# A change to a kernel

A Trainium2 kernel in raw Bass. Each change is traced through the code before it is run; then its result is given, and at the end why.

## The inputs

The reference program's inputs, by name, type and shape:

~~~text
x: float32 [1536, 512]
src: int32 [26112]
dst: int32 [26112]
edge_type_2: int32 [26112]
edge_weight: float32 [26112]
L0_gnn_img_feats: float32 [64, 36, 1024]
L0_gnn_Wf: float32 [512, 256]
L0_gnn_bf: float32 [256]
L0_gnn_Wi: float32 [1024, 256]
L0_gnn_bi: float32 [256]
L0_gnn_Wa: float32 [256, 1]
L0_gnn_ba: float32 [1]
L0_gnn_Wn: float32 [512, 512]
L0_gnn_bn: float32 [512]
L0_gnn_Wim: float32 [1024, 512]
L0_gnn_bim: float32 [512]
L0_gnn_Wap: float32 [1024, 512]
L0_gnn_bap: float32 [512]
L1_gnn_basis1: float32 [30, 512, 512]
L1_gnn_att1: float32 [2, 30]
L1_gnn_gate_w1: float32 [2, 512, 1]
L1_gnn_root1: float32 [512, 512]
L1_gnn_bias1: float32 [512]
L1_gnn_basis2: float32 [30, 512, 512]
L1_gnn_att2: float32 [2, 30]
L1_gnn_gate_w2: float32 [2, 512, 1]
L1_gnn_root2: float32 [512, 512]
L1_gnn_bias2: float32 [512]
L2_gnn_W1: float32 [512, 512]
L2_gnn_b1: float32 [512]
L2_gnn_Ws: float32 [4, 512, 512]
L2_gnn_bs: float32 [4, 512]
L2_gnn_eps: float32 [5]
L3_gnn_weight: float32 [512, 512]
L3_gnn_bias: float32 [512]
~~~

## The kernel

This version passes the check below. Parts that the changes do not touch are left out, as marked.

~~~python
import concourse.bass as bass
from concourse import mybir
from contextlib import ExitStack
F32, F16, BF16 = mybir.dt.float32, mybir.dt.float16, mybir.dt.bfloat16
I32 = mybir.dt.int32
ALU, ACT, AX = mybir.AluOpType, mybir.ActivationFunctionType, mybir.AxisListType
P = 128
N, D = 1536, 512
NT = N // P
E = 26112
ET = E // P
EC = ET + 4
ER = ET // 2
W = 16
NW = N // W
STEP = 3
SLOTS = 5
MOST = ET
TW = W * 2 * NT
AWW = W * NT
REL = 4
RING = 3
PAIRS_OF = {0: 2, 1: 4, 2: 4, 3: 2, 4: 2, 5: 2, 6: 2, 7: 2, 8: 0}
V_OF = {1: 0, 3: 1, 4: 2, 5: 3, 6: 4, 7: 5}
NORM_OF = {0: 0, 2: 1, 7: 2, 8: 3}
R_OF = {n: r for r, n in NORM_OF.items()}
BB_COUNT = {3: 2, 4: 2, 5: 3, 6: 3, 7: 4, 8: 4}
MEASURED = (0, 2, 4, 5, 6, 7)
N_SMALL = 7
LO_BY = 4096.0
RG, PJ = 36, 256
FAR = 1000.0
def tick(r, i):
    return NT * r + i + 1
def program(nc, ins, out):
    with ExitStack() as ctx:
        def sb(name, shape, dt):
            return ctx.enter_context(nc.sbuf_tensor(name, shape, dt))
        def sem(name):
            return ctx.enter_context(nc.semaphore(name))
        adj = sb("adj", [P, 3, NT, N], F16)
        hs = sb("hs", [P, 2, 2, NT, D], F16)
        xt = sb("xt", [P, NT, 4, P], F32)
        ident = sb("ident", [P, P], F32)
        ident16 = sb("ident16", [P, P], F16)
        psum = ctx.enter_context(nc.psum_tensor("psum", [P, 8, 512], F32))
        hflat = hs[:, :, :, :, :].rearrange("p a b c d -> p (a b c d)")
        wb = sb("wb", [P, 2, 4, D], F32)
        ua = sb("ua", [P, 2, D], F32)
        vt = sb("vt", [P, D], F32)
        ones = sb("ones", [P, P], BF16)
        img_t = sb("img_t", [P, 8, RG], F32)
        one_pad = sb("one_pad", [P, 64], F32)
        wa = sb("wa", [P, 2], F32)
        bcols = sb("bcols", [P, 2, 4], F32)
        pbias = sb("pbias", [P, 2, RG], F32)
        bcol = sb("bcol", [P, 8], F32)
        norm2 = sb("norm2", [P, NT], F32)
        sm = sb("sm", [P, 2, NT], F32)
        sml = sb("sml", [P, 2, 8], F32)
        lnst = sb("lnst", [P, 2, 12], F32)
        last_st = sb("last_st", [P, 12], F32)
        scl = sb("scl", [P, 9], F32)
        wsum = sb("wsum", [P, 2, 4], F32)
        scl_i = sb("scl_i", [P, 2], I32)
        epsc = sb("epsc", [P, 8], F32)
        gates = sb("gates", [P, 2, NT, 2], F32)
        attv = sb("attv", [P, 2, 2], F32)
        attc = sb("attc", [P, 2, 2], F32)
        attm = sb("attm", [P, 4], F32)
        attw = sb("attw", [P, 2, 33], F32)
        def part(buf, byte, shape, dt=F32):
            n = 1
            for d in shape:
                n *= d
            v = buf[:, byte // 2:(byte + n * 4) // 2].bitcast(dt)
            if len(shape) == 1:
                return v
            names = "abcd"[:len(shape)]
            return v.rearrange(f"p ({' '.join(names)}) -> p {' '.join(names)}", **{k: n_ for k, n_ in zip(names, shape)})
        H1 = 2 * NT * D * 2
        wt = part(hflat, 0, [4, D])
        wbm = part(hflat, 8192, [4, D])
        wi = part(hflat, 16384, [8, PJ])
        wn_t = part(hflat, 16384, [4, D])
        x_first = part(hflat, H1, [NT, D])
        proj = part(hflat, H1, [2, N])
        att_t = proj[:, 0, :]
        logit_t = proj[:, 1, :]
        g2 = part(hflat, H1 + 18432, [D])
        g_t = part(hflat, H1 + 20480, [4, RG])
        att = part(hflat, H1 + 22528, [NT, RG])
        first_st = part(hflat, H1 + 24256, [5, NT])
        moments = first_st[:, 0:2, :].rearrange("p a t -> p (a t)").rearrange("p (t a) -> p t a", a=2)
        img = ua[:, :, :].rearrange("p a n -> p (a n)")
        wf = wb[:, 0, :, 0:PJ]
        X_GROUPS = ((0, 4), (4, 7), (7, NT))
        X_ORDER = (9, 10, 11, 0, 1, 2, 3, 4, 5, 6, 7, 8)
        def x_group(i):
            return 0 if i < 4 else 1 if i < 7 else 2
        adj_flat = [adj[:, m, :, :].rearrange("p j n -> p (j n)") for m in range(3)]
        LOGIT = (2, 3, 7)
        LOTS = 3 * 9
        second = part(adj_flat[2], 0, [4, 512])
        halves_at = [[part(adj_flat[2], 8192, [4, 512])], [part(hflat, H1 + 12288, [3, 512]), part(adj_flat[2], 16384, [1, 512])]]
        def first_of(n, g):
            return halves_at[n % 2][0][:, g, :] if n % 2 == 0 or g < 3 else halves_at[1][1][:, 0, :]
        squares_in = adj_flat[2][:, 16 * D:18 * D].bitcast(BF16).rearrange("p (c n) -> p c n", c=2)
        squares4 = img.bitcast(BF16).rearrange("p (c n) -> p c n", c=4)
        wim = part(adj_flat[2], 18432, [8, D])
        wb_top = part(adj_flat[2], 18432 + 4096, [4, D])
        bap = part(adj_flat[2], 34816, [D])
        TS_HALF = 18432 // 2
        base = {0: (adj_flat[2], 18432), 1: (adj_flat[0], 8192), 2: (hflat, H1)}
        kit_of = [0, 1, 1, 2, 2, 2, 2, 2, 2]
        kits = {}
        for k, (buf, at0) in base.items():
            kits[k] = dict(xin=part(buf, at0, [2, D]), bb=part(buf, at0 + 4096, [2, D]),
                           mt=part(buf, at0 + 8192, [2, 4, P]), yb=part(buf, at0 + 12288, [2, D]))
        root = part(adj_flat[0], 0, [4, D])
        gate_rows = [part(adj_flat[2], 8192, [2, D]), part(adj_flat[0], 24576, [2, D])]
        gate_terms = [part(adj_flat[2], 0, [2, 2, D]), part(adj_flat[0], 28672, [2, 2, D])]
        def squares_of(r):
            v = ua[:, :, :] if r - 1 in NORM_OF else kits[kit_of[r - 1]]["yb"]
            return v.bitcast(BF16)[:, :, 0:D]
        sup = part(hflat, 0, [NT, D])
        aw = part(adj[:, 1:3, :, :].rearrange("p m j n -> p (m j n)"), 0, [NT, N])
        xs_dram = [nc.dram_tensor(f"x{k}_scratch", [N, D], F32, kind="Internal").ap() for k in range(3)]
        as_dram = nc.dram_tensor("as_scratch", [P, NT * N], F16, kind="Internal").ap()
        ts_dram = nc.dram_tensor("ts_scratch", [P, NT * N], F16, kind="Internal").ap()
        wc_dram = [nc.dram_tensor(f"comb{k}_scratch", [8, P, D], F32, kind="Internal").ap() for k in range(2)]
        aw_dram = nc.dram_tensor("aw_scratch", [P, NT, N], F32, kind="Internal").ap()
        flat = hs[:, :, :, :, :].rearrange("p a b c d -> p (a b c d)")
        at = 0
        def lay(n, dt, shape_str=None, **kw):
            nonlocal at
            size = n * (2 if dt in (F16, BF16) else 4) // 2
            v = flat[:, at:at + size]
            at += size
            if dt != F16:
                v = v.bitcast(dt)
            return v.rearrange(shape_str, **kw) if shape_str else v
        erow_i = lay(4 * 256, I32, "p (a e) -> p a e", a=4)
        erow = lay(4 * 256, F32, "p (a e) -> p a e", a=4)
        ecol = lay(4 * EC, F32, "p (a t) -> p a t", a=4)
        krel = lay(2 * 2 * EC, F32, "p (b a t) -> p b a t", b=2, a=2)
        iota_s = lay(REL * TW, F16)
        SLOT = P + TW // 2 + AWW
        pairs = [lay(2 * SLOT, F32, "p (k x) -> p k x", k=2)]
        looped = lay(SLOT, F32)
        basis = [flat[:, 0:4 * D * 2].bitcast(F32), lay(4 * D, F32)]
        for m in (1, 2):
            basis.append(adj[:, m, NT - 3:NT, :].rearrange("p j n -> p (j n)")[:, 0:4 * D * 2].bitcast(F32))
        FAR_CHUNKS = 52
        def basis_of(n):
            return (n + 1) % 4 if n < FAR_CHUNKS else (n + 1) % 2
        def nth_of(n):
            return len([m for m in range(n + 1) if basis_of(m) == basis_of(n)])
        def follower(n):
            return min([m for m in range(n + 1, 64) if basis_of(m) == basis_of(n)], default=None)
        aw_stage = xt[:, :, :, :].rearrange("p a b d -> p (a b d)")[:, 0:2 * NT * P].rearrange("p (k j d) -> p k j d", k=2, j=NT)
        span = lay(2 * 2 * NW, F32, "p (f h w) -> p f h w", f=2, h=2)
        spant = lay(2 * NW, F32, "p (h w) -> p h w", h=2)
        trange = lay(4, F32)
        win16 = lay(NW, F32)
        tileno = lay(4, F32)
        wcol = lay(8, F32)
        wrow = lay(4 * NW, F32, "p (a w) -> p a w", a=4)
        wrow_i = lay(4 * NW, I32, "p (a w) -> p a w", a=4)
        pick = lay(P, F32)
        rest = xt[:, :, :, :].rearrange("p a b d -> p (a b d)")[:, 2 * NT * P:]
        aw_row = rest[:, 0:N]
        erow_d = rest[:, N:N + 256]
        pairs.append(rest[:, N + 256:N + 256 + 2 * SLOT].rearrange("p (k x) -> p k x", k=2))
        onehots_at = [pairs[0][:, 0, :], pairs[0][:, 1, :], pairs[1][:, 0, :], pairs[1][:, 1, :], looped]
        onehot_s = [v[:, 0:P] for v in onehots_at]
        onehot_s16 = [v.bitcast(BF16).rearrange("p (s h) -> p h s", h=2)[:, 1, :] for v in onehot_s]
        onehot_t = [v[:, P:P + TW // 2].bitcast(F16) for v in onehots_at]
        onehot_w = [v[:, P + TW // 2:P + TW // 2 + AWW] for v in onehots_at]
        LOOPED = SLOTS - 1
        def static_slots(w):
            return 2 * (w % 2), 2 * (w % 2) + 1
        spare = wb[:, :, :, :].rearrange("p a b n -> p (a b n)")[:, 2 * NT * P:2 * NT * P + 2 * D].rearrange("p (k n) -> p k n", k=2)
        mixed = [ua[:, 0, :], ua[:, 1, :], spare[:, 0, :], spare[:, 1, :]]
        typed = wb[:, :, :, :].rearrange("p a b n -> p (a b n)").bitcast(F16)[:, 0:2 * 2 * NT * P].rearrange("p (k m j d) -> p k m j d", k=2, m=2, j=NT)
        assert 2 * at <= H1 + 7 * 2048
        c_ready = sem("c_ready")
        edges_in = sem("edges_in")
        side_ps, side_out = sem("side_ps"), sem("side_out")
        erow_ready = sem("erow_ready")
        ecol_ps = sem("ecol_ps")
        keys_ready = sem("keys_ready")
        span_ready = sem("span_ready")
        spant_ps = sem("spant_ps")
        wcol_ready = sem("wcol_ready")
        wrow_ps = sem("wrow_ps")
        ranges_ready = sem("ranges_ready")
        onehot_ready = [sem(f"onehot_ready{k}") for k in range(SLOTS)]
        onehot_free = [sem(f"onehot_free{k}") for k in range(SLOTS)]
        krel_ready = sem("krel_ready")
        win_free = [sem(f"win_free{b}") for b in range(RING)]
        typed_summed = sem("typed_summed")
        row_out = sem("row_out")
        dve_done = sem("dve_done")
        weights = {k: sem("in_" + k) for k in ("wf", "wi", "img", "wim", "small", "wn", "wt", "wbm", "bap", "ts_a", "ts_b", "ts_in", "root", "l1a", "l1b", "aw", "att", "as_out", "as_in")}
        gin_in = [sem(f"gin_in{k}") for k in range(6)]
        bias_in = {}
        x_in = [sem(f"x_in{k}") for k in range(NT // 3)]
        tiny = sem("tiny_ready")
        U_BANK = (2, 3, 6)
        x_ps, x_cp, x_sq = sem("x_ps"), sem("x_cp"), sem("x_sq")
        proj_ps, proj_cp = sem("proj_ps"), sem("proj_cp")
        imgt_ps, imgt_cp, ip_ps, pb_ready = sem("imgt_ps"), sem("imgt_cp"), sem("ip_ps"), sem("pbias_ready")
        ip_cp, ipt_ps, g_ps, g_cp = sem("ip_cp"), sem("ipt_ps"), sem("g_ps"), sem("g_cp")
        first_ready, second_ready, first_scaled, halves_ready, halves_used = [sem(x) for x in (
            "first_ready", "second_ready", "first_scaled", "halves_ready", "halves_used")]
        squared = sem("squared")
        wnt_ps, wnt_cp, fold_ps, fold_cp = sem("wn_turned_ps"), sem("wn_turned"), sem("folded_ps"), sem("folded")
        ct_ps, ct_ready = sem("ct_ps"), sem("ct_ready")
        lt_ready, ln_ps, logit_ready, exp_ready, att_ready, att_ps, att_cp = [sem(x) for x in (
            "logit_t_ready", "logit_ps", "logit_ready", "exp_ready", "att_ready", "att_ps", "att_t_ready")]
        gt_ps, gt_ready, g2_ps, g2_ready = sem("gt_ps"), sem("gt_ready"), sem("g2_ps"), sem("g2_ready")
# ... lines 223 to 230 left out
        t_ps, t_cp = sem("t_ps"), sem("t_cp")
# ... lines 232 to 236 left out
        gate_rows_in = [sem(f"gate_rows_in{l}") for l in range(2)]
        gate_terms_ready, gate_summed = sem("gate_terms_ready"), sem("gate_summed")
        lsm_neg, lsm_exp = sem("lsm_negmax"), sem("lsm_lnsum")
        basis_in = [sem(f"basis_in{k}") for k in range(4)]
# ... lines 241 to 245 left out
        FOLD_BANK = (4, 5, 6)
        U0_BANK = (4, 5, 6, 1)
        PROJ_BANK = (0, 4, 0)
        STD_GROUPS = ((0, 8), (8, 9), (9, 10), (10, 11), (11, 12))
        STD_AT = (0, 5, 7, 9, 11)
        NORMAL_AT = {8: (0,), 10: (1,), 11: (2, 3)}
        GATES_SOON = {9: (2,), 10: (5, 6), 11: (8,)}
        GATES_MID = {9: (3, 4), 10: (7,), 11: (9,)}
        GATES_END = {8: (0, 1)}
        BACK_FIRST = {9: 2, 10: 5, 11: 8}
        BACK_LAST = {8: (0, 1), 9: (3, 4), 10: (6, 7), 11: (9,)}
        def std_tick(n, i):
            return len(STD_GROUPS) + tick(n - 1, i)
        def group_of(i):
            return [k for k, (a, b) in enumerate(STD_GROUPS) if a <= i < b][0]
        block = ctx.enter_context(nc.Block())
        BLOCKS = N // P
        PER = P // W
        CH = 2 * 32
# ... lines 265 to 279 left out
        def evicted(w):
            return win_free[w % RING], w // RING + 2
        def staged_again(s):
            return lot_of[("turn", s - 2, 5)] + 1
        def leaves(n):
            kind, a, q = side[n]
            return kind == "turn" or q % 2 == 1
        def bank_of(n):
            kind, a, q = side[n]
            if kind == "basis":
                return 7
            return 6 + q % 2 if a == BLOCKS - 1 else 6
        def side_copied(n):
            return len([m for m in range(n + 1) if leaves(m)])
        def last_in_bank(n):
            return max([m for m in range(n) if leaves(m) and bank_of(m) == bank_of(n)], default=None)
# ... lines 296 to 298 left out
        FIRST_BITS, STEPS_BITS = ET.bit_length(), MOST.bit_length()
        PACKED = ((NW * MOST) << (FIRST_BITS + STEPS_BITS)) + (ET << STEPS_BITS) + MOST
        def unpack(v):
            why = "packed from values within these bounds"
            return (nc.s_assert_within((v >> STEPS_BITS) & ((1 << FIRST_BITS) - 1), 0, ET - 1, skip_runtime_bounds_check_because=why),
                    nc.s_assert_within(v & ((1 << STEPS_BITS) - 1), 1, MOST, skip_runtime_bounds_check_because=why),
                    nc.s_assert_within(v >> (FIRST_BITS + STEPS_BITS), 0, NW * MOST, skip_runtime_bounds_check_because=why))
        @block.sync
        def _(sp):
# ... lines 308 to 310 left out
            def load_chunk(n):
                l, c = n // (CH // 2), n % (CH // 2)
                c = c // 2 + 16 * (c % 2)
                sp.dma_start(basis[basis_of(n)][0:120, :], bases[l][:, c * (4 * D):(c + 1) * (4 * D)]).then_inc(basis_in[basis_of(n)], 16)
# ... lines 315 to 330 left out
            FIRST_SMALL = 8
            def x_load(g):
                a, b = X_GROUPS[g]
                sp.dma_start(x_first[:, a:b, :], ins["x"][P * a:P * b, :].rearrange("(k p) d -> p k d", p=P)).then_inc(x_in[g], 16)
# ... lines 335 to 340 left out
                    to, of = small[n - FIRST_SMALL]
                    sp.dma_start(to, of, allow_slow_non_contiguous=True).then_inc(weights["small"], 16)
                if follower(n):
                    sp.wait_ge(side_ps, lot + 1)
                    load_chunk(follower(n))
                    if follower(n) == CH - 1:
                        x_load(2)
                if c % 2 == 0:
                    continue
                sp.wait_ge(side_out, side_copied(lot))
                m = n // 2
                for q in range(4):
                    sp.dma_start(combs[l][q, c // 2, :, :], mixed[m % 4][32 * q:32 * q + 16, :]).then_inc(comb_out[m % 4], 16)
            sp.wait_ge(side_ps, len(side) - 5)
            def x_tile(src, i):
                return src[P * i:P * i + P, :]
            x_load(0)
            x_load(1)
            sp.wait_ge(side_ps, len(side))
            sp.wait_ge(typed_summed, BLOCKS)
            sp.dma_start(wf, ins["L0_gnn_Wf"].rearrange("(k p) n -> p k n", p=P)).then_inc(weights["wf"], 16)
            for k in range(4):
                sp.wait_ge(comb_out[k], 64 * 9)
            sp.dma_start(img[0:RG, :], ins["L0_gnn_img_feats"][0]).then_inc(weights["img"], 16)
            sp.dma_start(wi, ins["L0_gnn_Wi"].rearrange("(k p) n -> p k n", p=P)).then_inc(weights["wi"], 16)
            sp.dma_start(wb[:, 1, :, :], ins["L0_gnn_Wn"].rearrange("(k p) n -> p k n", p=P)).then_inc(weights["wn"], 16)
            sp.wait_ge(side_out, side_copied(len(side) - 1))
            sp.dma_start(ts_dram[:, 0:TS_HALF], adj_flat[2][:, 0:TS_HALF]).then_inc(weights["ts_a"], 16)
            wap = ins["L0_gnn_Wap"].rearrange("(h k p) n -> h p k n", h=2, p=P)
            sp.dma_start(wt, wap[0]).then_inc(weights["wt"], 16)
            sp.dma_start(ts_dram[:, TS_HALF:], adj_flat[2][:, TS_HALF:]).then_inc(weights["ts_b"], 16)
            sp.wait_ge(weights["ts_b"], 16)
            sp.dma_start(wim, ins["L0_gnn_Wim"].rearrange("(k p) n -> p k n", p=P)).then_inc(weights["wim"], 16)
            sp.dma_start(wbm, wap[1]).then_inc(weights["wbm"], 16)
            sp.dma_start(bap[0:RG, :], ins["L0_gnn_bap"].unsqueeze(0).broadcast_to([RG, D])).then_inc(weights["bap"], 16)
            def bias(slot, k, of):
                sp.dma_start(kits[k]["bb"][:, slot, :], of.unsqueeze(0).broadcast_to([P, D])).then_inc(bb_in[slot], 16)
            def norm_tiles(n, k, src, dst, early=None, late=None):
                for i in range(NT + 2):
                    if i == 2 and early:
                        early()
                    if i < NT:
                        if i >= 2:
                            sp.wait_ge(var_ready, tick(n, i - 2))
                        sp.dma_start(kits[k]["xin"][:, i % 2, :], x_tile(src, i)).then_inc(res_in[i % 2], 16)
                    if i == NT + 1 and late:
                        late()
                    if i >= 2:
                        sp.wait_ge(y_ready, tick(n, i - 2))
                        sp.dma_start(x_tile(dst, i - 2), kits[k]["yb"][:, i % 2, :]).then_inc(y_out[i % 2], 16)
            def relation(l, t):
                sp.dma_start(wb[:, t, :, :], wc_dram[l][4 * t:4 * t + 4].rearrange("j p o -> p j o")).then_inc(weights["l1" + "ab"[l]], 16)
            def roots(l):
                sp.dma_start(root, ins[f"L1_gnn_root{l + 1}"].rearrange("(k p) n -> p k n", p=P)).then_inc(weights["root"], 16)
            def first_load(i):
                if i >= 2:
                    sp.wait_ge(var_ready, i - 1)
                sp.dma_start(kits[0]["xin"][:, i % 2, :], x_tile(ins["x"], i)).then_inc(res_in[i % 2], 16)
            def first_store(i):
                sp.wait_ge(y_ready, tick(0, i))
                sp.dma_start(x_tile(xs_dram[0], i), kits[0]["yb"][:, i % 2, :]).then_inc(y_out[i % 2], 16)
            def gin_weights(l):
                r = 3 + l
                w_in = ins["L2_gnn_W1"] if l == 0 else ins["L2_gnn_Ws"][l - 1]
                sp.dma_start(wb[:, r % 2, :, :], w_in.rearrange("(k p) n -> p k n", p=P)).then_inc(gin_in[l], 16)
            def gin_bias(l):
                bias((3 + l) % 2, 2, ins["L2_gnn_b1"] if l == 0 else ins["L2_gnn_bs"][l - 1])
            sp.wait_ge(g_ps, 1)
            first_load(0)
            first_load(1)
            sp.wait_ge(wnt_ps, 4)
            relation(0, 1)
            sp.wait_ge(u_ps, tick(0, NT - 1))
            relation(0, 0)
            sp.dma_start(as_dram, adj_flat[0]).then_inc(weights["as_out"], 16)
            def gate_load(l):
                sp.dma_start(gate_rows[l], ins[f"L1_gnn_gate_w{l + 1}"].rearrange("r d o -> o r d").broadcast_to([P, 2, D])).then_inc(gate_rows_in[l], 16)
            for i in range(2, 10):
                first_load(i)
            sp.wait_ge(halves_used, LOTS)
            gate_load(0)
            first_store(0)
            first_store(1)
            first_load(10)
            for i in range(2, 5):
                first_store(i)
            first_load(11)
            for i in range(5, 9):
                first_store(i)
            sp.wait_ge(acc_ps, tick(0, NT - 1))
            sp.wait_ge(weights["as_out"], 16)
            roots(0)
            for l in range(2):
                bias(l, 1, ins[f"L1_gnn_bias{l + 1}"])
            gate_load(1)
            for i in range(9, NT):
                first_store(i)
            for k in range(2):
                sp.wait_ge(y_out[k], 16 * 6)
            sp.wait_ge(t_ps, tick(0, NT - 1))
            sp.wait_ge(gate_summed, NT)
            sp.dma_start(adj_flat[2], ts_dram).then_inc(weights["ts_in"], 16)
            sp.wait_ge(u_ps, tick(1, NT - 1))
            for t in range(2):
                relation(1, t)
            sp.wait_ge(o_ps, tick(1, NT - 1))
            roots(1)
            sp.wait_ge(u_ps, tick(2, NT - 1))
            gin_weights(0)
            def gin_biases():
                sp.wait_ge(acc_ps, tick(2, NT - 1))
                gin_bias(0)
                gin_bias(1)
            norm_tiles(1, 1, xs_dram[0], xs_dram[1], late=gin_biases)
            gin_weights(1)
            for k in range(2):
                sp.wait_ge(y_out[k], 16 * 12)
            sp.wait_ge(t_ps, tick(2, NT - 1))
            sp.dma_start(adj_flat[0], as_dram).then_inc(weights["as_in"], 16)
            sp.dma_start(aw, aw_dram).then_inc(weights["aw"], 16)
            for l in range(2, 5):
                sp.wait_ge(u_ps, tick(1 + l, NT - 1))
                gin_weights(l)
                sp.wait_ge(u_lo, tick(1 + l, NT - 1))
                gin_bias(l)
            sp.wait_ge(u_ps, tick(6, NT - 1))
            sp.dma_start(wb[:, 0, :, :], ins["L3_gnn_weight"].rearrange("(k p) n -> p k n", p=P)).then_inc(gin_in[5], 16)
            sp.wait_ge(u_lo, tick(6, NT - 1))
            bias(0, 2, ins["L3_gnn_bias"])
            norm_tiles(2, 2, xs_dram[1], xs_dram[2])
            norm_tiles(3, 2, xs_dram[2], out)
            for k in range(2):
                sp.wait_ge(y_out[k], 16 * 6 * 4)
        @block.gpsimd
        def _(pool):
            pool.memset(ident[:], 0.0).then_inc(c_ready, 1)
            pool.wait_ge(c_ready, 1)
            pool.affine_select(out=ident[:], in_=ident[:], compare_op=ALU.not_equal, fill=1.0, base=0,
                               pattern=[[-1, P]], channel_multiplier=1).then_inc(c_ready, 1)
            pool.wait_ge(c_ready, 2)
            pool.tensor_copy(pick[0:30, 0:120].rearrange("p (b j) -> p b j", j=4), ident[0:30, 0:30].unsqueeze(2).broadcast_to([30, 30, 4])).then_inc(picked, 1)
            pool.iota(win16, [[W, NW]], base=0, channel_multiplier=0,
                      allow_small_or_imprecise_dtypes=True).then_inc(c_ready, 1)
            pool.iota(tileno[:, 0:2], [[1, 2]], base=1, channel_multiplier=2,
                      allow_small_or_imprecise_dtypes=True).then_inc(c_ready, 1)
            pool.iota(tileno[:, 2:4], [[-1, 2]], base=int(FAR), channel_multiplier=-2,
                      allow_small_or_imprecise_dtypes=True).then_inc(c_ready, 1)
            pool.memset(attw[:], 0.0).then_inc(c_ready, 1)
            pool.iota(iota_s, [[1, REL * TW]], base=0, channel_multiplier=0,
                      allow_small_or_imprecise_dtypes=True).then_inc(c_ready, 1)
            pool.tensor_copy(ident16[:], ident[:])
            pool.memset(ones[:], 1.0)
            pool.memset(one_pad[:, 0:31], 0.0)
            pool.memset(one_pad[:, 31:32], 1.0)
            pool.memset(one_pad[:, 32:64], 0.0)
            pool.memset(bcol[:, 5:6], 1e-5).then_inc(c_ready, 1)
            for k in range(SLOTS):
                pool.sem_inc(onehot_free[k], 1)
            for k in range(4):
                pool.sem_inc(comb_out[k], 64)
            for b in range(RING):
                pool.sem_inc(win_free[b], 1)
            pool.sem_inc(row_out, 16)
            pool.wait_ge(keys_ready, 1)
            for a in range(2):
                x = pool.tensor_copy(krel[:, 0, a, :], ecol[:, 1 + a, :])
            x.then_inc(krel_ready, 1)
            pool.wait_ge(krel_ready, 1)
            for a, by in ((0, REL * TW), (1, REL * AWW)):
                x = pool.tensor_scalar(krel[:, 1, a, :], krel[:, 0, a, :], float(-by), None, ALU.add)
            x.then_inc(krel_ready, 1)
            n_all = 0
            for r in range(8):
                pool.wait_ge(w2_col, r + 1)
                if r:
                    pool.wait_ge(scale_ready, r)
                pool.partition_all_reduce(scl[:, 3:4], scl[:, 8:9], P, bass.bass_isa.ReduceOp.add).then_inc(w2_all, 1)
                if r in MEASURED:
                    n_all += 1
                    pool.wait_ge(r2_col, n_all)
                    pool.partition_all_reduce(scl[:, 5:6], scl[:, 4:5], P, bass.bass_isa.ReduceOp.max).then_inc(r2_all, 1)
        @block.vector
        def _(dve):
            n_dve = [0]
            def step(ins_):
                n_dve[0] += 1
                ins_.then_inc(dve_done, 1)
                dve.wait_ge(dve_done, n_dve[0])
            dve.wait_ge(edges_in, 64)
            dve.tensor_scalar(erow_i[0:ER, 3, :], erow_i[0:ER, 0, :], P - 1, None, ALU.bitwise_and)
            dve.tensor_copy(erow_d[0:ER, :], erow_i[0:ER, 1, :])
            step(dve.tensor_scalar(erow_i[0:ER, 0, :], erow_i[0:ER, 0, :], 7, None, ALU.logical_shift_right))
            dve.tensor_copy(erow[0:ER, 0, :], erow_i[0:ER, 3, :])
            dve.tensor_scalar(erow[0:ER, 1, :], erow_i[0:ER, 2, :], 0.0, float(NT), ALU.not_equal, ALU.mult)
            step(dve.tensor_copy(erow[0:ER, 2, :], erow_i[0:ER, 0, :]))
            step(dve.tensor_tensor(erow[0:ER, 1, :], erow[0:ER, 1, :], erow[0:ER, 2, :], ALU.add))
            dve.scalar_tensor_tensor(erow[0:ER, 1, :], erow_d[0:ER, :], float(2 * NT), erow[0:ER, 1, :], ALU.mult, ALU.add)
            dve.scalar_tensor_tensor(erow[0:ER, 2, :], erow_d[0:ER, :], float(NT), erow[0:ER, 2, :], ALU.mult, ALU.add).then_inc(erow_ready, 1)
            dst2 = erow_d[0:ER, :].rearrange("p (h e) -> p h e", h=2)
            dve.tensor_reduce(trange[0:ER, 0:2], dst2, AX.X, ALU.min)
            step(dve.tensor_reduce(trange[0:ER, 2:4], dst2, AX.X, ALU.max))
# ... lines 542 to 591 left out
            def window(w):
                return dve.value_load(wrow_i[0:1, 0, w:w + 1], min_val=0, max_val=PACKED)
            def sum_types(s):
                for k in range(RING):
                    dve.wait_ge(*evicted(PER * s + PER - 1 - k))
                dve.tensor_tensor(adj[:, 0, :, P * s:P * s + P], typed[:, s % 2, 0, :, :], typed[:, s % 2, 1, :, :], ALU.add).then_inc(typed_summed, 1)
            dve.wait_ge(c_ready, 7)
            def sources(w, t):
                dve.tensor_tensor(pairs[w % 2][:, :, 0:P], iota_s[:, 0:P].unsqueeze(1).broadcast_to([P, 2, P]),
                                  ecol[:, 0, bass.ds(t, 2)].unsqueeze(2).broadcast_to([P, 2, P]), ALU.is_equal)
            def source(k, t):
                dve.tensor_scalar(onehot_s[k], iota_s[:, 0:P], ecol[:, 0, bass.ds(t, 1)], None, ALU.is_equal)
            def keys(k, t, n, u):
                dve.tensor_scalar(onehot_t[k], iota_s[:, TW * u:TW * u + TW], krel[:, n % 2, 0, bass.ds(t, 1)], None, ALU.is_equal)
                dve.tensor_scalar(onehot_w[k], iota_s[:, AWW * u:AWW * u + AWW], krel[:, n % 2, 1, bass.ds(t, 1)],
                                  ecol[:, 3, bass.ds(t, 1)], ALU.is_equal, ALU.mult).then_inc(onehot_ready[k], 1)
# ... lines 608 to 636 left out
            def projected(c):
                for h in range(2):
                    dve.wait_ge(proj_ps, 2 * c + h + 1)
                    dve.tensor_copy(proj[:, h, 512 * c:512 * c + 512], psum[:, PROJ_BANK[c] + h, :]).then_inc(proj_cp, 1)
            def wn_turned(ks):
                for q in ks:
                    dve.wait_ge(wnt_ps, q + 1)
                    dve.tensor_copy(wn_t[:, q, :], psum[:, 6 + q % 2, :]).then_inc(wnt_cp, 1)
# ... lines 645 to 661 left out
            def squares_through(r):
                return sum(PAIRS_OF[q] for q in range(r + 1))
            def weight_sum(r):
                dve.wait_ge(sq_ready, squares_through(r))
                if r:
                    dve.wait_ge(w2_all, r)
                dve.tensor_reduce(scl[:, 8:9], wsum[:, r % 2, 0:PAIRS_OF[r]], AX.X, ALU.add).then_inc(w2_col, 1)
            def next_weight_sum(i, r):
                if i == 10 and r < 8:
                    weight_sum(r)
# ... lines 672 to 695 left out
            def norm_end(n, i, k, st, y):
                kit = kits[k]
                dve.wait_ge(std_ready, std_tick(n, i))
                step(dve.reciprocal(st[:, 9:10], st[:, 8:9]))
                if tick(n, i) > 2:
                    t = NT * n + i
                    dve.wait_ge(y_out[i % 2], 16 * (t // 2))
                if n < 3 and i >= 2:
                    dve.wait_ge(t_ps, tick(R_OF[n], i - 2))
                dve.tensor_scalar(kit["yb"][:, i % 2, :], y, st[:, 6:7], st[:, 9:10], ALU.subtract, ALU.mult).then_inc(y_ready, 1)
                dve.wait_ge(y_ready, tick(n, i))
            kit = kits[0]
            n_halves = [0]
            def softmax_turn(c):
                dve.wait_ge(halves_used, 9 * c + 9)
                dve.tensor_scalar(logit_t[:, 512 * c:512 * c + 512], psum[:, LOGIT[c], :], bcol[:, 4:5], None, ALU.add).then_inc(lt_ready, 1)
            def softmax_shift(c):
                dve.wait_ge(ln_ps, c + 1)
                logits = psum[:, LOGIT[c], :].rearrange("p (i g c) -> p i g c", i=4, g=4)[:, :, :, 0:9]
                step(dve.tensor_reduce(sm[:, 0, 4 * c:4 * c + 4], logits, AX.XY, ALU.max))
                for g in range(4):
                    x = dve.tensor_tensor(att[:, 4 * c:4 * c + 4, 9 * g:9 * g + 9], logits[:, :, g, :], sm[:, 0, 4 * c:4 * c + 4].unsqueeze(2).broadcast_to([P, 4, 9]), ALU.subtract)
                x.then_inc(logit_ready, 1)
            def softmax_end(c):
                mine = att[:, 4 * c:4 * c + 4, :]
                dve.wait_ge(exp_ready, c + 1)
                step(dve.tensor_reduce(sm[:, 1, 4 * c:4 * c + 4], mine, AX.X, ALU.add))
                step(dve.reciprocal(sm[:, 1, 4 * c:4 * c + 4], sm[:, 1, 4 * c:4 * c + 4]))
                dve.tensor_tensor(mine, mine, sm[:, 1, 4 * c:4 * c + 4].unsqueeze(2).broadcast_to([P, 4, RG]), ALU.mult).then_inc(att_ready, 1)
            def softmax_back(c):
                dve.wait_ge(att_ps, c + 1)
                dve.tensor_copy(att_t[0:RG, 512 * c:512 * c + 512], psum[0:RG, LOGIT[c], :]).then_inc(att_cp, 1)
            def halves():
                n = n_halves[0]
                if n == LOTS:
                    return
                n_halves[0] += 1
# ... lines 733 to 739 left out
                for v in halves_at[n % 2]:
                    groups = v.shape[1]
                    x = dve.scalar_tensor_tensor(v, second[:, g:g + groups, :], wa[:, 1:2], v, ALU.mult, ALU.add)
                    g += groups
                x.then_inc(halves_ready, 1)
                if n == 9:
                    softmax_turn(0)
# ... lines 747 to 750 left out
            def folded(f):
                dve.wait_ge(fold_ps, f + 1)
                to = wb[:, 0, f, :] if f < 4 else wb_top[:, f - 4, :]
                x = dve.tensor_copy(to, psum[:, FOLD_BANK[f % 3], :])
                x.then_inc(fold_cp, 1)
                if f < 4:
                    dve.wait_ge(fold_cp, f + 1)
                    dve.tensor_tensor(squares4[:, f, :], to, to, ALU.mult).then_inc(squared, 1)
# ... lines 759 to 804 left out
            def gate_products(l, i):
                if i == 0:
                    dve.wait_ge(gate_rows_in[l], 16)
                row = kits[0]["yb"][:, i % 2, :] if l == 0 else ua[:, i % 2, :]
                if l == 0:
                    dve.wait_ge(y_ready, tick(0, i))
                else:
                    dve.wait_ge(relu_ready, tick(0, i))
                if i >= 2:
                    dve.wait_ge(gate_summed, tick(l, i - 2))
                dve.tensor_tensor(gate_terms[l][:, i % 2, :, :], row.unsqueeze(1).broadcast_to([P, 2, D]), gate_rows[l], ALU.mult).then_inc(gate_terms_ready, 1)
            def normal(k):
                a, b = STD_GROUPS[k]
                dve.wait_ge(std_ready, k + 1)
                step(dve.reciprocal(first_st[:, 3, a:b], first_st[:, 2, a:b]))
                dve.scalar_tensor_tensor(first_st[:, 4, a:b], moments[:, a:b, 0], -1.0, first_st[:, 3, a:b], ALU.mult, ALU.mult).then_inc(norm_ready, 1)
# ... lines 821 to 861 left out
            def layernorm(n, i, k, y):
                st = lnst[:, i % 2, :]
                step(dve.bn_stats(st[:, 0:6], y))
                dve.bn_aggr(st[:, 6:8], st[:, 0:6]).then_inc(var_ready, 1)
                norm_end(n, i, k, st, y)
# ... lines 867 to 906 left out
            def own(i):
                return xt[:, i, :, :].rearrange("p k n -> p (k n)")
            def log_softmax_end(i):
                v, st = kit["yb"][:, i % 2, :], lnst[:, i % 2, :]
                dve.wait_ge(lsm_exp, i + 1)
                step(dve.tensor_tensor(sml[:, i % 2, 3:4], sml[:, i % 2, 0:1], sml[:, i % 2, 2:3], ALU.subtract))
                dve.wait_ge(res_in[i % 2], 16 * ((2 * NT + i) // 2 + 1))
                dve.wait_ge(y_out[i % 2], 16 * ((2 * NT + i) // 2))
                if i >= 2:
                    dve.wait_ge(t_ps, tick(7, i - 2))
                step(dve.scalar_tensor_tensor(v, ua[:, i % 2, :], sml[:, i % 2, 3:4], kit["xin"][:, i % 2, :], ALU.add, ALU.add))
                step(dve.bn_stats(st[:, 0:6], v))
                dve.bn_aggr(st[:, 6:8], st[:, 0:6]).then_inc(var_ready, 1)
            def normed(i):
                v, st = kit["yb"][:, i % 2, :], lnst[:, i % 2, :]
                dve.wait_ge(std_ready, std_tick(2, i))
                step(dve.tensor_scalar(st[:, 10:11], st[:, 7:8], 1e-5, st[:, 9:10], ALU.add, ALU.mult))
                step(dve.tensor_scalar(st[:, 10:11], st[:, 10:11], st[:, 9:10], -0.5, ALU.mult, ALU.mult))
                step(dve.tensor_scalar(st[:, 9:10], st[:, 10:11], 1.5, st[:, 9:10], ALU.add, ALU.mult))
                dve.tensor_scalar(v, v, st[:, 6:7], st[:, 9:10], ALU.subtract, ALU.mult).then_inc(y_ready, 1)
# ... lines 927 to 979 left out
                dve.bn_aggr(st[:, 6:8], last_st[:, :]).then_inc(var_ready, 1)
                norm_end(3, i, 2, st, vt[:, :])
        @block.scalar
        def _(act):
            for l in range(2):
                act.dma_start(attv[0:30, l, :], ins[f"L1_gnn_att{l + 1}"].rearrange("t b -> b t"), allow_slow_non_contiguous=True).then_inc(weights["att"], 16)
            act.wait_ge(ranges_ready, 1)
            def side_lot(n, kind, a, q):
                if not leaves(n):
                    return
                bank = psum[:, bank_of(n), :]
                act.wait_ge(side_ps, n + 1)
                if kind == "basis":
                    m = (a * (CH // 2) + q) // 2
                    act.wait_ge(comb_out[m % 4], 64 * (m // 4 + 1))
                    act.activation(mixed[m % 4], bank, ACT.Copy).then_inc(side_out, 1)
                elif q == 1:
                    for t in range(2):
                        x = act.activation(adj[:, 1 + t, a, (1 - t) * 1024:(1 - t) * 1024 + 512],
                                           bank.bitcast(F16)[:, t * 512:t * 512 + 512], ACT.Copy)
                    x.then_inc(side_out, 1)
                elif q < 3:
                    act.activation(adj[:, 1 + q // 2, a, q // 2 * 512:q // 2 * 512 + 1024],
                                   bank.bitcast(F16), ACT.Copy).then_inc(side_out, 1)
                else:
                    if q == 3:
                        act.wait_ge(row_out, 16 * (a + 1))
                    act.activation(aw_row[:, 512 * (q - 3):512 * (q - 2)], bank, ACT.Copy).then_inc(side_out, 1)
                    if q == 5:
                        act.wait_ge(side_out, side_copied(n))
                        act.dma_start(aw_dram[:, a, :], aw_row).then_inc(row_out, 16)
            def move_keys(n):
                act.wait_ge(krel_ready, n)
                for a, by in ((0, REL * TW), (1, REL * AWW)):
                    x = act.activation(krel[:, n % 2, a, :], krel[:, (n - 1) % 2, a, :], ACT.Copy, bias=float(-by))
                x.then_inc(krel_ready, 1)
            following = act.value_load(wrow_i[0:1, 2, 0:1], min_val=1, max_val=NW * MOST)
            for w in range(NW):
                s, u, b = w // PER, w % PER, w % RING
                through = following
                if w + 1 < NW:
                    following = act.value_load(wrow_i[0:1, 2, w + 1:w + 2], min_val=1, max_val=NW * MOST)
                if u == 0 and s >= 2:
                    act.wait_ge(side_ps, staged_again(s))
                    act.wait_ge(typed_summed, s - 1)
                act.wait_ge(onehot_free[LOOPED], through + 1)
                act.activation(typed[:, s % 2, :, :, W * u:W * u + W],
                               win[b][:, 0, 0:TW].rearrange("p (d m j) -> p m j d", d=W, m=2), ACT.Copy)
                act.activation(aw_stage[:, s % 2, :, W * u:W * u + W],
                               win[b][:, 1, 0:AWW].rearrange("p (d j) -> p j d", d=W), ACT.Copy).then_inc(win_free[b], 1)
                if w % REL == REL - 1 and w // REL + 2 < NW // REL:
                    move_keys(w // REL + 2)
                for lot in by_window[w]:
                    side_lot(*lot)
            n_act = [0]
            def step(ins_):
                n_act[0] += 1
                ins_.then_inc(act_done, 1)
                act.wait_ge(act_done, n_act[0])
            for n, i in enumerate(X_ORDER):
                act.wait_ge(x_in[x_group(i)], 16)
                if n:
                    act.wait_ge(x_sq, n)
                act.activation(vt[:, :], x_first[:, i, :], ACT.Square, accum_out=norm2[:, i:i + 1]).then_inc(x_sq, 1)
            n_sq = [PAIRS_OF[0]]
            def square_sums(r, slot, c, squares):
                act.wait_ge(sq_ready, n_sq[0])
                n_sq[0] += 1
                k = 2 * slot + c // 2 if r < 3 else c // 2
                act.activation(squares, wb[:, slot, c:c + 2, :], ACT.Square, accum_out=wsum[:, r % 2, k:k + 1]).then_inc(sq_ready, 1)
            def softmax_exp(c):
                act.wait_ge(logit_ready, c + 1)
                act.activation(att[:, 4 * c:4 * c + 4, :], att[:, 4 * c:4 * c + 4, :], ACT.Exp).then_inc(exp_ready, 1)
            def next_square_sums(r, i):
                k = i - 5
                if 0 <= k < PAIRS_OF[r]:
                    if k == 0:
                        act.wait_ge(weights["l1" + "ab"[r - 1]] if r < 3 else gin_in[r - 3], 32 if r < 3 else 16)
                    square_sums(r, k // 2 if r < 3 else r % 2, 2 * (k % 2), squares_of(r))
            act.wait_ge(pb_ready, 1)
            act.wait_ge(weights["ts_a"], 16)
            for n in range(LOTS):
                c, a = divmod(n, 9)
                if a == 0:
                    act.wait_ge(proj_cp, 2 * c + 2)
                if n >= 2:
                    act.wait_ge(halves_used, n - 1)
                for g in range(4):
                    x = act.activation(first_of(n, g), proj[:, 0, 512 * c:512 * c + 512], ACT.Tanh, bias=pbias[:, 0, 9 * g + a:9 * g + a + 1])
                x.then_inc(first_ready, 1)
                if n == 11:
                    softmax_exp(0)
                if n:
                    act.wait_ge(halves_ready, n)
                for g in range(4):
                    x = act.activation(second[:, g, :], proj[:, 1, 512 * c:512 * c + 512], ACT.Tanh, bias=pbias[:, 1, 9 * g + a:9 * g + a + 1])
                x.then_inc(second_ready, 1)
                if n == 19:
                    softmax_exp(1)
            softmax_exp(2)
            act.wait_ge(halves_used, LOTS)
            act.wait_ge(weights["l1a"], 32)
            for t in range(2):
                for c in (0, 2):
                    square_sums(1, t, c, squares_in)
            def gate_sums(l, i):
                act.wait_ge(gate_terms_ready, tick(l, i))
                for t in range(2):
                    x = act.activation(gate_terms[l][:, i % 2, t, :], gate_terms[l][:, i % 2, t, :], ACT.Copy, accum_out=gates[:, 0, i, t:t + 1])
                x.then_inc(gate_summed, 1)
            def gate_ends(l):
                act.wait_ge(gate_summed, tick(l, NT - 1))
                act.activation(gates[:, 0, :, :], gates[:, 0, :, :], ACT.Sigmoid).then_inc(gate_sig, 1)
            def first_std(k):
                a, b = STD_GROUPS[k]
                act.wait_ge(var_ready, b)
                act.activation(first_st[:, 2, a:b], moments[:, a:b, 1], ACT.Sqrt, bias=bcol[:, 5:6]).then_inc(std_ready, 1)
            for i in range(NT + 1):
                if i < NT:
                    if i in STD_AT:
                        first_std(STD_AT.index(i))
                    act.wait_ge(norm_ready, group_of(i) + 1)
                    if i >= 2:
                        act.wait_ge(y_out[i % 2], 16 * (i // 2))
                        act.wait_ge(t_ps, tick(0, i - 2))
                        act.wait_ge(gate_terms_ready, tick(0, i - 2))
                    act.activation(kits[0]["yb"][:, i % 2, :], xt[:, i, :, :].rearrange("p k n -> p (k n)"), ACT.Identity,
                                   bias=first_st[:, 4, i:i + 1], scale=first_st[:, 3, i:i + 1]).then_inc(y_ready, 1)
                if i == NT:
                    gate_sums(0, NT - 1)
                    gate_ends(0)
                if i:
                    j = i - 1
                    act.wait_ge(t_ps, tick(0, j))
                    act.wait_ge(y_ready, tick(0, j))
                    act.activation(xt[:, j, :, :].rearrange("p k n -> p (k n)"), psum[:, 6 + j % 2, :], ACT.Copy).then_inc(t_cp, 1)
                    if j < NT - 1:
                        gate_sums(0, j)
            def transposed(r, i):
                act.wait_ge(t_ps, tick(r, i))
                act.activation(xt[:, i, :, :].rearrange("p k n -> p (k n)"), psum[:, 7, :], ACT.Copy).then_inc(t_cp, 1)
                next_square_sums(r + 1, i)
            def std(n, i):
                act.wait_ge(var_ready, tick(n, i))
                act.activation(lnst[:, i % 2, 8:9], lnst[:, i % 2, 7:8], ACT.Sqrt, bias=bcol[:, 5:6]).then_inc(std_ready, 1)
            def rstd(i):
                st = lnst[:, i % 2, :]
                act.wait_ge(var_ready, tick(2, i))
                step(act.activation(st[:, 8:9], st[:, 7:8], ACT.Ln, bias=bcol[:, 5:6]))
                act.activation(st[:, 9:10], st[:, 8:9], ACT.Exp, scale=-0.5).then_inc(std_ready, 1)
            def relu(r, i):
                act.wait_ge(acc_read, tick(r, i))
                act.activation(ua[:, i % 2, :], ua[:, i % 2, :], ACT.Relu).then_inc(relu_ready, 1)
                act.wait_ge(relu_ready, tick(V_OF[r], i))
                act.activation(kits[kit_of[r]]["mt"][:, i % 2, :, :].rearrange("p k n -> p (k n)"), ua[:, i % 2, :], ACT.Square,
                               accum_out=norm2[:, i:i + 1]).then_inc(v_ready, 1)
            def u_hi_tile(r, i):
                if r < 8 and i == 0:
                    act.wait_ge(scale_ready, 1 + r)
                act.wait_ge(u_ps, tick(r, i))
                if r < 8:
                    act.activation(hs[:, 0, 0, i, :], psum[:, U_BANK[i % 3], :], ACT.Copy, scale=scl[:, 0:1]).then_inc(u_hi, 1)
                else:
                    act.activation(sup[:, i, :], psum[:, U_BANK[i % 3], :], ACT.Copy).then_inc(u_hi, 1)
            SOON = 2
            for l in range(2):
                r = 1 + l
                act.wait_ge(gate_ready, l + 1)
                for i in range(NT):
                    act.wait_ge(u_ps, tick(r, i))
                    for t in range(2):
                        x = act.activation(hs[:, t, 0, i, :], psum[:, 2 + 2 * (i % 2) + t, :], ACT.Copy, scale=gates[:, 1, i, t:t + 1])
                    x.then_inc(u_hi, 1)
                for i in range(NT + 1):
                    if l == 0:
                        if i < NT:
                            relu(r, i)
                        else:
                            gate_sums(1, NT - 1)
                            gate_ends(1)
                    elif i < NT:
                        std(1, i)
                    else:
                        for soon in range(SOON):
                            u_hi_tile(3, soon)
                    if i:
                        transposed(r, i - 1)
                        if l == 0 and i < NT:
                            gate_sums(1, i - 1)
            for l in range(5):
                r = 3 + l
                for i in range(SOON, NT):
                    u_hi_tile(r, i)
                if l == 4:
                    act.preload_act_table_set("natural_log_exp_and_others")
                for i in range(NT):
                    if l < 4:
                        relu(r, i)
                        if i:
                            transposed(r, i - 1)
                        continue
# ... lines 1181 to 1205 left out
        def _(pe):
# ... lines 1207 to 1250 left out
            X_SOON = 2
            def x_turn(n):
                i = X_ORDER[n]
                pe.wait_ge(x_in[x_group(i)], 16)
                if n >= 4:
                    pe.wait_ge(x_cp, n - 3)
                for k in range(4):
                    x = pe.transpose(psum[:, 4 + n % 4, P * k:P * k + P], x_first[:, i, P * k:P * k + P], ident[:])
                x.then_inc(x_ps, 1)
            def window(w):
                return pe.value_load(wrow_i[0:1, 0, w:w + 1], min_val=0, max_val=PACKED)
            def counts(b, k, first):
                pe.matmul(win[b][:, 0, 0:TW], onehot_s16[k], onehot_t[k], start=first, stop=True, skip_group_check=True)
                pe.matmul(win[b][:, 1, 0:AWW], onehot_s[k], onehot_w[k], start=first, stop=True, skip_group_check=True).then_inc(onehot_free[k], 1)
# ... lines 1265 to 1283 left out
            def image_turned():
                pe.wait_ge(weights["img"], 16)
                for k in range(8):
                    x = pe.transpose(psum[:, 2, RG * k:RG * k + RG], img[0:RG, P * k:P * k + P], ident[0:RG, 0:RG])
                x.then_inc(imgt_ps, 1)
            def projected(c):
                pe.wait_ge(x_cp, NT if c else 7)
                if c == 2:
                    pe.wait_ge(proj_cp, 2)
                for h in range(2):
                    for k in range(4):
                        x = pe.matmul(psum[:, PROJ_BANK[c] + h, :].rearrange("p (a n) -> p a n", a=4), wf[:, k, P * h:P * h + P], xt[:, 4 * c:4 * c + 4, k, :], start=k == 0, stop=k == 3)
                    x.then_inc(proj_ps, 1)
                    if c == 0 and h == 0:
                        image_turned()
            def wn_turned(ks):
                for q in ks:
                    if q >= 2:
                        pe.wait_ge(wnt_cp, q - 1)
                    for k in range(4):
                        x = pe.transpose(psum[:, 6 + q % 2, P * k:P * k + P], wb[:, 1, k, P * q:P * q + P], ident[:])
                    x.then_inc(wnt_ps, 1)
# ... lines 1306 to 1323 left out
            def rows(bank, i, w, first=True, last=True):
                for k in range(4):
                    x = pe.matmul(psum[:, bank, :], xt[:, i, k, :], w[:, k, :], start=first and k == 0, stop=last and k == 3)
                return x
# ... lines 1328 to 1343 left out
            def back(i):
                for k in range(4):
                    x = pe.transpose(psum[:, 7, P * k:P * k + P], src_t(i)[:, P * k:P * k + P], ident[:])
                return x
# ... lines 1348 to 1365 left out
            def softmax_turn(c):
                pe.wait_ge(lt_ready, c + 1)
                for k in range(4):
                    x = pe.transpose(psum[:, LOGIT[c], P * k:P * k + P], logit_t[:, 512 * c + P * k:512 * c + P * k + P], ident[:])
                x.then_inc(ln_ps, 1)
            def softmax_back(c):
                pe.wait_ge(att_ready, c + 1)
                for k in range(4):
                    x = pe.transpose(psum[0:RG, LOGIT[c], P * k:P * k + P], att[:, 4 * c + k, :], ident[:])
                x.then_inc(att_ps, 1)
            def dots():
                n = n_dots[0]
                if n == LOTS:
                    return
                n_dots[0] += 1
                c, a = divmod(n, 9)
                if n == 9:
                    pe.wait_ge(pb_ready, 1)
                pe.wait_ge(halves_ready, n + 1)
                for g in range(4):
                    x = pe.matmul(psum[32 * g:32 * g + 32, LOGIT[c], :], one_pad[:, 31 - a:63 - a], first_of(n, g), start=a == 0, stop=a == 8)
                x.then_inc(halves_used, 1)
                if n == 9:
                    softmax_turn(0)
                if n == 18:
                    softmax_turn(1)
            def folded(f):
                if f >= 3:
                    pe.wait_ge(fold_cp, f - 2)
                w = wt if f < 4 else wbm
                for k in range(4):
                    x = pe.matmul(psum[:, FOLD_BANK[f % 3], :], wn_t[:, k, P * (f % 4):P * (f % 4) + P], w[:, k, :], start=k == 0, stop=k == 3)
                x.then_inc(fold_ps, 1)
# ... lines 1399 to 1450 left out
            def turned_back(j):
                pe.wait_ge(y_ready, tick(0, j))
                if j >= 2:
                    pe.wait_ge(t_cp, tick(0, j - 2))
                for k in range(4):
                    x = pe.transpose(psum[:, 6 + j % 2, P * k:P * k + P], kits[0]["yb"][:, j % 2, P * k:P * k + P], ident[:])
                x.then_inc(t_ps, 1)
# ... lines 1458 to 1538 left out
def kernel(**inputs):
# ... lines 1540 to 1544 left out
    for name, a in inputs.items():
        a = np.ascontiguousarray(a)
        arrays[f"in_{name}"] = a
        aps[name] = nc.dram_tensor(f"in_{name}", a.shape, mybir.dt.from_np(a.dtype), kind="ExternalInput").ap()
    out = nc.dram_tensor("out", [N, D], F32, kind="ExternalOutput").ap()
# ... lines 1550 to 1553 left out
~~~

## The check

Each version is built for the chip and then run in the instruction-level simulator with its race detector on. The run must end, and the outputs must be finite and agree with the reference within bounds. A version can fail by a data race, a semaphore race, a deadlock, NaN or inf, wrong values, a read of memory that it has not written, or a refusal by the build. The simulator fills memory that was never written with NaN and refuses most reads of bytes that still belong to an earlier tile.

## Change 1, to the kernel above

~~~diff
--- before.py
+++ after.py
@@ -105,7 +105,7 @@
         halves_at = [[part(adj_flat[2], 8192, [4, 512])], [part(hflat, H1 + 12288, [3, 512]), part(adj_flat[2], 16384, [1, 512])]]
         def first_of(n, g):
             return halves_at[n % 2][0][:, g, :] if n % 2 == 0 or g < 3 else halves_at[1][1][:, 0, :]
-        squares_in = adj_flat[2][:, 16 * D:18 * D].bitcast(BF16).rearrange("p (c n) -> p c n", c=2)
+        squares_in = adj_flat[2][:, 0:2 * D].bitcast(BF16).rearrange("p (c n) -> p c n", c=2)
         squares4 = img.bitcast(BF16).rearrange("p (c n) -> p c n", c=4)
         wim = part(adj_flat[2], 18432, [8, D])
         wb_top = part(adj_flat[2], 18432 + 4096, [4, D])
@@ -118,8 +118,8 @@
             kits[k] = dict(xin=part(buf, at0, [2, D]), bb=part(buf, at0 + 4096, [2, D]),
                            mt=part(buf, at0 + 8192, [2, 4, P]), yb=part(buf, at0 + 12288, [2, D]))
         root = part(adj_flat[0], 0, [4, D])
-        gate_rows = [part(adj_flat[2], 8192, [2, D]), part(adj_flat[0], 24576, [2, D])]
-        gate_terms = [part(adj_flat[2], 0, [2, 2, D]), part(adj_flat[0], 28672, [2, 2, D])]
+        gate_rows = [part(hflat, H1 + 14336, [2, D]), part(adj_flat[0], 24576, [2, D])]
+        gate_terms = [part(hflat, H1 + 6144, [2, 2, D]), part(adj_flat[0], 28672, [2, 2, D])]
         def squares_of(r):
             v = ua[:, :, :] if r - 1 in NORM_OF else kits[kit_of[r - 1]]["yb"]
             return v.bitcast(BF16)[:, :, 0:D]
@@ -438,7 +438,7 @@
             for k in range(2):
                 sp.wait_ge(y_out[k], 16 * 6)
             sp.wait_ge(t_ps, tick(0, NT - 1))
-            sp.wait_ge(gate_summed, NT)
+            sp.wait_ge(gate_terms_ready, NT)
             sp.dma_start(adj_flat[2], ts_dram).then_inc(weights["ts_in"], 16)
             sp.wait_ge(u_ps, tick(1, NT - 1))
             for t in range(2):
@@ -1077,7 +1077,7 @@
                 if n == 19:
                     softmax_exp(1)
             softmax_exp(2)
-            act.wait_ge(halves_used, LOTS)
+            act.wait_ge(halves_ready, LOTS)
             act.wait_ge(weights["l1a"], 32)
             for t in range(2):
                 for c in (0, 2):
~~~

### Trace

1. Hunks in order.
 - `squares_in` moves from bytes 16384..18432 of `adj_flat[2]` to bytes 0..2048, same shape and dtype.
 - `gate_rows[0]` (4096 bytes) moves from `adj_flat[2]` to hflat H1+14336..18432. `gate_terms[0]` (2*2*512*4 = 8192 bytes) moves to H1+6144..14336.
 - SP, before reloading `adj_flat[2]`, waits `gate_terms_ready` 12 instead of `gate_summed` 12.
 - ACT, before its round-1 squares, waits `halves_ready` 27 instead of `halves_used` 27.

2. `squares_in` bytes. `second` occupies 0..8192 of `adj_flat[2]`; `halves_at[0]` follows at 8192..16384. So the new scratch lies on `second`, groups 0 and 1 in part. Could DVE still read `second` when ACT squares into it? Its reader is `dve.scalar_tensor_tensor(v, second[:, g:g + groups, :], ...)`, whose last piece carries `x.then_inc(halves_ready, 1)`. With LOTS = 27, the value 27 follows lot n=26, the last. ACT's wait is exactly that value. ACT itself is the writer of `second`, and the lot's reads follow its `second_ready`.

3. Does dropping `halves_used` 27 on ACT lose an order? Lot 26 is even, so PE's dots read 8192..16384, disjoint from 0..2048. Besides, `softmax_exp(2)` stands just before and waits `logit_ready` 3; DVE's `softmax_shift(2)` waits `ln_ps` 3; PE's `softmax_turn(2)` waits `lt_ready` 3; DVE's `softmax_turn(2)` waits `halves_used` 27. The old order still holds through that chain.

4. The four squares (t=0,1; c=0,2) share the scratch. `act.wait_ge(sq_ready, n_sq[0])` precedes each, so the writes are successive. The earlier DMA out of these bytes is covered by ACT's `ts_a` wait of 16.

5. `gate_rows[0]` at H1+14336..18432. `halves_at[1][0]` spans H1+12288..18432, so groups 1 and 2 are under the new DMA. The last odd lot is n=25. SP issues `gate_load(0)` after `sp.wait_ge(halves_used, LOTS)`, which PE posts after reading each lot; ACT's Tanh and DVE's in-place update precede PE through the ready semaphores. `g2` begins at H1+18432, adjacent and untouched. `x_first` also covered these bytes, but its contents were consumed before `halves_at[1][0]` replaced them.

6. `gate_terms[0]` at H1+6144..14336 covers `logit_t` (proj's second half, 6144..12288) and group 0 of `halves_at[1][0]`. Could DVE's first product overwrite logits that PE has yet to transpose? `gate_products(0, 0)` waits `y_ready` 1. ACT posts that in the loop after `softmax_exp(2)`, which depends on `ln_ps` 3, posted after the last logit transpose. PE's dots on group 0 are covered by `halves_used` 27 in the same chain. `att_t` is H1..6144 and ends where the terms start.

7. Trips: i=0 uses slot 0 at H1+6144..10240; i=1 uses slot 1 at 10240..14336; i=6 reuses slot 0 after `gate_summed` 5; i=11 uses slot 1 after `gate_summed` 10. The rows are waited for once with `gate_rows_in[0]` 16.

8. Later owners. In round 1 ACT writes `hs[:, 1, 0, i, :]` at H1+1024*i; i=6..11 land on 6144..12288, the new terms. ACT first waits `gate_ready` 1 and, before that, `gate_ends(0)` waits `gate_summed` 12. So all products and in-place sums are finished. Kit 2 (H1..16384) has its first printed SP load, `gin_bias(0)`, after `acc_ps` tick(2,11). The round-0 lo writes are not printed; `att` and `first_st`, live in the hs second half during round 0, show that plane is not wholly given to round-0 operands.

9. SP reload of all 36864 bytes of `adj_flat[2]`. Among what remains there is kit 0: `yb` at 30720..34816. Its readers are the stores (`y_out` 96 each), PE's transposes (`t_ps` 12) and DVE's products. `gate_terms_ready` 12 covers the last product's read. ACT's `gate_sums(0, 11)` may still run, but it now touches hflat, not `adj_flat[2]`. The new `squares_in` writes precede ACT's `y_ready` posts on a strict FIFO engine, and `t_ps` 12 follows those. The `xin` reads lead to the statistics before each normalised tile.

10. Semaphore and legality. `gate_terms_ready` is incremented only by DVE, reaching 12 with layer 0 and 24 with layer 1. SP's wait for 12 needs only layer-0 products, whose inputs (rows, `yb`, `gate_summed` 10) do not depend on the reload, so no cycle arises. The new views are 4-byte aligned SBUF operands starting at partition 0; for operands of engine instructions and plain DMAs the Trainium skill states only element alignment.

11. No fault is found. The riskiest new access is the terms over `logit_t`, closed by `softmax_exp(2)` standing behind `ln_ps` 3 ahead of every `y_ready`. Residual doubt lies in the unprinted `u_tile` and `aggregate`. The forecast is a pass.

Verdict before the run: it passes the check (chance of passing: 89 in 100).

### Result

The version passed the check. It also gave the right result on a Trainium2 chip.

## Why change 1 passed

A near version failed with a data race:

~~~text
RaceCondition: Single-core race (core 0)
WRITE(adj) without proper synchronization with prior op READ(adj) which is DVE instruction #1147, but this WRITE is only synchronized with DVE instructions through #1146. The current op is SDMA packets on HWDGE queue of SP (qSPDynamicHW) engines 0,1,2,3,4,5,6,7,8,9,10,11,12,13,14,15 (#248 on engine 0).
Prior Instruction I-11734 : DVE TensorTensor wait:S[gate_summed]>=9 out=[dt.float32@hs_set+7680:[[12288, 128], [1, 1024]]] in=[dt.float32@adj_set+26112:[[27648, 128], [0, 2], [1, 512]], dt.float32@hs_set+9728:[[12288, 128], [1, 1024]]] op=AluOpType.mult  update:S[gate_terms_ready]++1
[cut]
~~~

From that version to this one:

~~~diff
--- before.py
+++ after.py
@@ -439,4 +439,5 @@
                 sp.wait_ge(y_out[k], 16 * 6)
             sp.wait_ge(t_ps, tick(0, NT - 1))
+            sp.wait_ge(gate_terms_ready, NT)
             sp.dma_start(adj_flat[2], ts_dram).then_inc(weights["ts_in"], 16)
             sp.wait_ge(u_ps, tick(1, NT - 1))
~~~

The place that could most easily have broken is SP's reload `sp.dma_start(adj_flat[2], ts_dram)`. It overwrites 36864 bytes, among them kit 0's `yb` at 30720..34816. DVE reads those rows in `gate_products(0, i)`.

The waits on `y_out` (stores) and `t_ps` (PE's transposes) reach DVE through ACT, which waits `gate_terms_ready` for tile i-2 before it writes tile i of `yb`. They cover the products up to i = 9 and leave 10 and 11 open. `sp.wait_ge(gate_terms_ready, NT)` covers those too: the increment sits on the product itself, so 12 means that all of DVE's layer-0 reads of `yb` have ended.

The near version lacks exactly that line, and its message names the pair. The SP write to `adj` is unordered with a DVE `TensorTensor` that reads `adj_set+26112`. Counted in fp32, that is byte 104448; less 73728 for two planes it is 30720, slot 0 of `yb`. Its wait `gate_summed>=9` makes it i = 10.

The instruction's output, `hs_set+7680`, is byte 30720 = H1+6144, so the terms already lay in hflat. Thus the reads of `yb` need the wait, while ACT's sums do not touch the reloaded plane, and `gate_summed` could be given up.

The deciding rule comes from the code, and the message confirms it: a DMA that overwrites bytes which compute on another engine reads must, with no barrier between, wait on a semaphore that their last reader raises, or on a later one that follows from it, as `gate_summed` 12 did before the change.

The trace in hindsight. The forecast was right. Step 9 decided it: it lists three kinds of reader of `yb` and gives DVE's products to `gate_terms_ready` 12.

Step 2 is false in "groups 0 and 1 in part": `squares_in` is 2048 bytes and each group of `second` is 512*4 = 2048 bytes, so it covers group 0 exactly. The order found there is unaffected.

Step 8 guesses about the round-0 lo writes from the place of `att` and `first_st`; those writes are left out. Steps 3 and 6 rest on `softmax_turn(2)` being called on DVE and PE, though the printed lines of `dots` show only 0 and 1. The pass settles these doubts as far as the check goes, and the correct chip result fits it.

To carry over. When scratch moves out of a region that a DMA reloads, and the wait on its consumer is dropped, list every engine that still reads or writes the region and check that the DMA waits, directly or through a chain, on a semaphore that each last reader or writer raises, or on a later one that follows from it.
